# A change to a kernel

A Trainium2 kernel in raw Bass. Each change is traced through the code before it is run; then its result is given, and at the end why.

## The inputs

From the reference program:

~~~python
kernel_name = 'mk_xattn_ffn_d1_seqx_r8_95a137'
~~~

The reference program's inputs, by name, type and shape:

~~~text
x: float32 [4, 256, 128]
ctx_1024: float32 [4, 64, 128]
L0_xattn_Wq: float32 [128, 1024]
L0_xattn_Wk: float32 [128, 1024]
L0_xattn_Wv: float32 [128, 1024]
L0_xattn_Wo: float32 [1024, 128]
L0_ffn_router_w: float32 [32, 128]
L0_ffn_expert_weights: float32 [32, 128, 128]
~~~

## The kernel

This version passes the check below. Parts that the changes do not touch are left out, as marked.

~~~python
from contextlib import ExitStack
import numpy as np
import concourse.bass as bass
from concourse import mybir
F32 = mybir.dt.float32
F32R = mybir.dt.float32r
U32 = mybir.dt.uint32
ALU = mybir.AluOpType
ACT = mybir.ActivationFunctionType
AX = mybir.AxisListType
P = 128
B, N, D = 4, 256, 128
M = 64
H, DH = 16, 64
E = 32
NT = B * N // P
TB = N // P
C = H * DH // P
BANK = 512
EB = BANK // D
EC = E // EB
EPS = 1e-5
WARM_UP = 8
SCALE = DH ** -0.5
ND, NA = 4, 4
DVE_MERGED = 3
def dve_chunks(j):
    return (2, 3, 6, 7) if j < NT - 1 else (1, 3, 5, 7)
SUMMED_BY_PE = 2
FB = 4
def of_k(b):
    return [("K", b, half) for half in range(2)]
def of_v(b):
    return [("V", b, half) for half in range(2)]
def of_g(b):
    return [("G", b, half, head) for half in range(2) for head in range(2)]
def of_u(b):
    return [("U", b, half) for half in range(2)]
def of_f(j, *chunks):
    return [("F", j, c) for c in chunks] if 0 <= j < NT else []
JOBS = [job for step in (
    of_k(0), of_g(0), of_v(0), of_u(0), of_k(2), of_v(2), of_u(1), of_g(2), of_u(2),
    of_f(0, 0, 1, 2, 3, 4, 5, 6, 7), of_u(3),
    *(of_f(j, 0, 1, 2, 3, 4, 5, 6, 7) for j in range(1, NT))) for job in step]
PLACE = {job: n for n, job in enumerate(JOBS)}
FILLS = [job for job in JOBS if job[0] != "F"]
def by_act(f):
    return f[0] in "VUG" or (f[0] == "K" and f[2] == 0)
def by_dve(f):
    return f[0] in "VG" or (f[0] == "K" and f[2] == 1)
def act_fills(n):
    return sum(by_act(f) for f in FILLS[:n])
def dve_fills(n):
    return sum(by_dve(f) for f in FILLS[:n])
def filled(what, b):
    return FILLS.index((what, b // 2 * 2, 1, 1) if what == "G" else (what, b, 1)) + 1
def build(nc, x, xT, ctxT, wk, wqT, wv, wo, rwT, we, ident_d, iota_d, out):
    with ExitStack() as ctx:
        def sb(name, shape, dt=F32):
            return ctx.enter_context(nc.sbuf_tensor(name, shape, dt))
        def sem(name):
            return ctx.enter_context(nc.semaphore(name))
# ... lines 63 to 66 left out
        wq_sb = sb("wq_sb", [P, C, P])
# ... lines 68 to 77 left out
        kt = sb("kt", [P, C, B, M])
        vt_bd = sb("vt_bd", [P, C, B, 2 * M])
        g_hi = sb("g_hi", [P, B, H * M], F32R)
        g_lo = sb("g_lo", [P, B, H * M], F32R)
        u_sb = sb("u_sb", [P, B, C, D])
        wq_sum = sb("wq_sum", [P, C])
        wq_mean = sb("wq_mean", [P, C])
# ... lines 85 to 122 left out
        sim = ctx.enter_context(nc.psum_tensor("sim", [P, 2 * BANK], F32))
        attn_ps, misc_ps, *slot_ps = [
            ctx.enter_context(nc.psum_tensor(n, [P, BANK], F32))
# ... lines 126 to 133 left out
        zeroed = sem("zeroed")
        zeros_ready = sem("zeros_ready")
        fill_ready = sem("fill_ready")
        fill_act = sem("fill_act")
        fill_dve = sem("fill_dve")
# ... lines 139 to 142 left out
        wq_mean_done = sem("wq_mean_done")
        wq_ready = [sem("wq0_ready"), sem("wq1_ready")]
# ... lines 145 to 188 left out
        def in_dve(k):
            return k // EC * ND + sum(c < k % EC for c in dve_chunks(k // EC))
        def banks_of_pool(j):
            return NA - SUMMED_BY_PE * (j == NT - 1)
        def in_act(k):
            return k - in_dve(k)
        def bank_of(job):
            return slot_ps[PLACE[job] % FB]
        def centre_wq(engine, wait_ge, n):
            w = slice(n * C // 2, (n + 1) * C // 2)
            wait_ge(wq_mean_done, n + 1)
            engine.tensor_tensor(wq_sb[:, w, :], wq_sb[:, w, :],
                                 wq_mean[:, w].unsqueeze(2).broadcast_to([P, C // 2, D]),
                                 ALU.subtract).then_inc(wq_ready[n], 1)
        def g_pair(g, job):
            _, b, half, head = job
            return g[:, b:b + 2, half * BANK:(half + 1) * BANK].rearrange("p b (c h k) -> p b c h k", c=4, h=2)[:, :, :, head, :]
        def g_bank(ps):
            return ps[:, :].rearrange("p (c b k) -> p b c k", c=4, b=2)
        def steps():
            for i in range(2, NT + 2):
                yield (i, *(0 <= i - d < NT for d in range(2)))
        @block.sync
        def _(sp):
            sp.dma_start(ctx_t[:, :, :], ctxT).then_inc(ld["ctx"], 16)
            for n in range(2):
                w = slice(n * C // 2, (n + 1) * C // 2)
                sp.dma_start(wq_sb[:, w, :], wqT[:, w, :]).then_inc(ld[f"wq{n}"], 16)
                if n == 0:
                    w = slice(H * DH // 2, H * DH)
                    sp.dma_start(wk_sb[:, w], wk[:, w]).then_inc(ld["wk1"], 16)
            sp.dma_start(xin_t[:, 0:4, :], xT[:, 0:4, :]).then_inc(ld["xT0"], 16)
            sp.dma_start(x_in[:, 0:4, :], x[:, 0:4, :]).then_inc(ld["x0"], 16)
            sp.dma_start(wv_sb[:, :], wv).then_inc(ld["wv"], 16)
            sp.dma_start(wo_sb[:, :, :], wo).then_inc(ld["wo"], 16)
            sp.dma_start(ident[:, :], ident_d).then_inc(ld["ident"], 16)
            sp.dma_start(xin_t[:, 4:8, :], xT[:, 4:8, :]).then_inc(ld["xT1"], 16)
            sp.dma_start(x_in[:, 4:8, :], x[:, 4:8, :]).then_inc(ld["x1"], 16)
            sp.dma_start(iota[:, :], iota_d).then_inc(ld["iota"], 16)
            sp.dma_start(rw_sb[:, :], rwT).then_inc(ld["rw"], 16)
            for n in range(4):
                w = slice(n * E * D // 4, (n + 1) * E * D // 4)
                sp.dma_start(we_sb[:, w], we[:, w]).then_inc(ld[f"we{n}"], 16)
            for j in range(NT):
                sp.wait_ge(o_ready, j + 1)
                sp.dma_start(out[:, j, :], o_sb[:, j, :]).then_inc(out_stored, 16)
            sp.wait_ge(out_stored, 16 * NT)
        @block.tensor
        def _(pe):
            taken = iter(JOBS)
            def take(job):
                assert next(taken) == job, job
                n = PLACE[job] - FB
                if n < 0:
                    return
                before = JOBS[n]
                if before[0] != "F":
                    f = FILLS.index(before) + 1
                    if by_act(before):
                        pe.wait_ge(fill_act, act_fills(f))
                    if by_dve(before):
                        pe.wait_ge(fill_dve, dve_fills(f))
                elif before[2] in dve_chunks(before[1]):
                    pe.wait_ge(acc_step, EB * in_dve(EC * before[1] + before[2] + 1))
                else:
                    pe.wait_ge(act_weighed, in_act(EC * before[1] + before[2] + 1))
            def fill_k(b, half):
                take(("K", b, half))
                if b == 0:
                    if half == 0:
                        pe.wait_ge(ld["ctx"], 16)
                    pe.wait_ge(ld[f"wk{half}"], 16)
                ps = bank_of(("K", b, half))
                for q in range(4):
                    c = 4 * half + q
                    mm = nc.tensor.matmul(ps[:, q * P:(q + 1) * P], wk_sb[:, c * P:(c + 1) * P], ctx_t[:, b:b + 2, :],
                                          start=True, stop=True)
                mm.then_inc(fill_ready, 1)
            def fill_g(b, half):
                take(("G", b, half, 0))
                take(("G", b, half, 1))
                k = FILLS.index(("K", b, half)) + 1
                pe.wait_ge(fill_act, act_fills(k))
                pe.wait_ge(fill_dve, dve_fills(k))
                if b == 0:
                    pe.wait_ge(wq_ready[half], 1)
                for q in range(4):
                    c = 4 * half + q
                    for head in range(2):
                        rows = slice(head * DH, (head + 1) * DH)
                        mm = nc.tensor.matmul(bank_of(("G", b, half, head))[:, q * P:(q + 1) * P],
                                              wq_sb[rows, c, :], kt[rows, c, b:b + 2, :], start=True, stop=True)
                        if q == 3:
                            mm.then_inc(fill_ready, 1)
            def fill_v(b, half):
                take(("V", b, half))
                if b == 0 and half == 0:
                    pe.wait_ge(ld["wv"], 16)
                ps = bank_of(("V", b, half))
                for q in range(4):
                    c = 4 * half + q
                    mm = nc.tensor.matmul(ps[:, q * P:(q + 1) * P], wv_sb[:, c * P:(c + 1) * P], ctx_t[:, b:b + 2, :],
                                          start=True, stop=True)
                mm.then_inc(fill_ready, 1)
            def fill_u(b, half):
                take(("U", b, half))
                v = FILLS.index(("V", b // 2 * 2, half)) + 1
                pe.wait_ge(fill_act, act_fills(v))
                pe.wait_ge(fill_dve, dve_fills(v))
                if b == 0:
                    pe.wait_ge(ld["wo"], 16)
                ps = bank_of(("U", b, half))
                for q in range(4):
                    c = 4 * half + q
                    mm = nc.tensor.matmul(ps[:, q * P:(q + 1) * P], vt_bd[:, c, b, :], wo_sb[:, c, :],
                                          start=True, stop=True)
                mm.then_inc(fill_ready, 1)
            def scores(i):
                b = i // TB
                if i:
                    pe.wait_ge(shifted, i)
                if i % TB == 0:
                    pe.wait_ge(fill_dve, dve_fills(filled("G", b)))
                if i % 4 == 0:
                    pe.wait_ge(xin_lo_ready, i // 4 + 1)
                for s in range(2):
                    w = slice(s * BANK, (s + 1) * BANK)
                    nc.tensor.matmul(sim[:, w], xin_hi[:, i, :], g_hi[:, b, w], start=True, stop=False)
                    nc.tensor.matmul(sim[:, w], xin_hi[:, i, :], g_lo[:, b, w], start=False, stop=False)
                    mm = nc.tensor.matmul(sim[:, w], xin_lo[:, i, :], g_hi[:, b, w], start=False, stop=True)
                mm.then_inc(sim_ready, 1)
            def turn_attn(i, half):
                if half == 0:
                    pe.wait_ge(norm_done, i + 1)
                if 2 * i + half >= 1:
                    pe.wait_ge(attnT_copied, 2 * i + half)
                for q in range(4):
                    c = 4 * half + q
                    mm = nc.tensor.transpose(attn_ps[:, q * P:(q + 1) * P],
                                             prob[:, i % 2, 2 * c:2 * c + 2, :], ident[:, :])
                mm.then_inc(attnT_ready, 1)
            def attend(i):
                pe.wait_ge(attnT_copied, 2 * i + 2)
                if i:
                    pe.wait_ge(w_ready, i)
                if i % TB == 0:
                    pe.wait_ge(fill_act, act_fills(filled("U", i // TB)))
                for c in range(C):
                    mm = nc.tensor.matmul(av_ps, at[:, i % 2, c, :], u_sb[:, i // TB, c, :],
                                          start=(c == 0), stop=(c == C - 1))
                mm.then_inc(av_ready, 1)
            def turn_xn(i):
                pe.wait_ge(xn_ready, i + 1)
                nc.tensor.transpose(xnT_ps, xn[:, i % 2, :], ident[:, :]).then_inc(xnT_ready, 1)
            def router(i):
                pe.wait_ge(xt_split, i + 1)
                if i == 0:
                    pe.wait_ge(ld["rw"], 16)
                nc.tensor.matmul(logits_ps, xt[:, i % 2, :], rw_sb[:, :], start=True, stop=True).then_inc(logits_ready, 1)
            def ffn(j, *chunks):
                if not 0 <= j < NT:
                    return
                for c in chunks:
                    take(("F", j, c))
                    if c == 0:
                        pe.wait_ge(xt_split, j + 1)
                    if j == 0 and c % 2 == 0:
                        pe.wait_ge(we_lo_ready, c // 2 + 1)
                    o = bank_of(("F", j, c))[:, :]
                    w = slice(c * BANK, (c + 1) * BANK)
                    nc.tensor.matmul(o, xt_hi[:, j % 2, :], we_hi[:, w], start=True, stop=False)
                    nc.tensor.matmul(o, xt_hi[:, j % 2, :], we_lo[:, w], start=False, stop=False)
                    nc.tensor.matmul(o, xt_lo[:, j % 2, :], we_hi[:, w], start=False,
                                     stop=True).then_inc(ffn_ready, 1)
            def sum_banks():
                for n in range(NA * NT - SUMMED_BY_PE, NA * NT):
                    pe.wait_ge(act_weighed, n + 1)
                    for q in range(EB):
                        mm = nc.tensor.matmul(attn_ps[:, 0:D], ident[:, :], abuf[n % len(abuf)][:, q * D:(q + 1) * D],
                                              start=(n == NA * NT - SUMMED_BY_PE and q == 0),
                                              stop=(n == NA * NT - 1 and q == EB - 1))
                mm.then_inc(banks_summed, 1)
            pe.wait_ge(zeros_ready, 1)
            for _ in range(WARM_UP):
                nc.tensor.matmul(slot_ps[0][:, 0:P], zeros[:, :], zeros[:, :], start=True, stop=True)
            fill_k(0, 0)
            fill_k(0, 1)
            fill_g(0, 0)
            fill_g(0, 1)
            fill_v(0, 0)
            fill_v(0, 1)
            scores(0)
            fill_u(0, 0)
            fill_u(0, 1)
            fill_k(2, 0)
            fill_k(2, 1)
            fill_v(2, 0)
            fill_v(2, 1)
            scores(1)
            turn_attn(0, 0)
            fill_u(1, 0)
            turn_attn(0, 1)
            fill_u(1, 1)
            attend(0)
            fill_g(2, 0)
            fill_g(2, 1)
            turn_xn(0)
            fill_u(2, 0)
            router(0)
            fill_u(2, 1)
            turn_attn(1, 0)
            for i, tile0, tile1 in steps():
                if tile0:
                    scores(i)
                if tile1:
                    turn_attn(i - 1, 1)
                ffn(i - 2, 0)
                if tile1:
                    attend(i - 1)
                ffn(i - 2, 1, 2, 3, 4)
                if tile1:
                    turn_xn(i - 1)
                ffn(i - 2, 5)
                if tile1:
                    router(i - 1)
                ffn(i - 2, 6)
                if tile0:
                    turn_attn(i, 0)
                ffn(i - 2, 7)
                if i == 2:
                    fill_u(3, 0)
                    fill_u(3, 1)
            sum_banks()
        @block.vector
        def _(dve):
            def mean_wq(n):
                w = slice(n * C // 2, (n + 1) * C // 2)
                dve.wait_ge(ld[f"wq{n}"], 16)
                nc.vector.tensor_reduce(wq_sum[:, w], wq_sb[:, w, :], AX.X, ALU.add).then_inc(wq_summed, 1)
                dve.wait_ge(wq_summed, n + 1)
                nc.vector.tensor_scalar(wq_mean[:, w], wq_sum[:, w], 1.0 / D, None, ALU.mult).then_inc(wq_mean_done, 1)
            def variance_1(q):
                dve.wait_ge(ld[f"x{q}"], 16)
                for t in range(4 * q, 4 * q + 4):
                    nc.vector.bn_stats(st1[:, t, :], x_in[:, t, :]).then_inc(stats1, 1)
                for t in range(4 * q, 4 * q + 4):
                    dve.wait_ge(stats1, 4 * q + t + 1)
                    nc.vector.bn_aggr(mv1[:, t, :], st1[:, t, :]).then_inc(stats1, 1)
                dve.wait_ge(stats1, 8 * q + 8)
                nc.vector.tensor_scalar(ve1[:, 4 * q:4 * q + 4], mv1[:, 4 * q:4 * q + 4, 1], EPS, SCALE ** -2,
                                        ALU.add, ALU.mult).then_inc(ve1_ready, 1)
            def rest_x(q):
                dve.wait_ge(xin_hi_ready, q + 1)
                t = slice(4 * q, 4 * q + 4)
                nc.vector.tensor_tensor(xin_lo[:, t, :], xin_t[:, t, :], xin_hi[:, t, :].bitcast(F32),
                                        ALU.subtract).then_inc(xin_lo_ready, 1)
            def max_of(i):
                dve.wait_ge(sim_ready, i + 1)
                nc.vector.tensor_reduce(nmax[:, i % 2, :], sim[:, :].rearrange("p (h k) -> p h k", h=H),
                                        AX.X, ALU.max, negate=True).then_inc(nmax_done, 1)
            def shift(i):
                dve.wait_ge(nmax_done, i + 1)
                if i >= 2:
                    dve.wait_ge(attnT_ready, 2 * (i - 1))
                nc.vector.tensor_tensor(prob[:, i % 2, :, :], sim[:, :].rearrange("p (h k) -> p h k", h=H),
                                        nmax[:, i % 2, :].unsqueeze(2).broadcast_to([P, H, M]),
                                        ALU.add).then_inc(shifted, 1)
            def sum_of(i):
                dve.wait_ge(exp_done, i + 1)
                nc.vector.tensor_reduce(psum_h[:, i % 2, :], prob[:, i % 2, :, :], AX.X, ALU.add).then_inc(sum_done, 1)
            def sum_inverse(i):
                dve.wait_ge(sum_done, i + 1)
                if i >= 2:
                    dve.wait_ge(norm_done, i - 1)
                nc.vector.reciprocal(rsum_h[:, i % 2, :], psum_h[:, i % 2, :]).then_inc(rsum_ready, 1)
            def residual(i):
                dve.wait_ge(av_ready, i + 1)
                nc.vector.tensor_tensor(x1[:, i, :], av_ps, x_in[:, i, :], ALU.add).then_inc(x1_done, 1)
            def stats_2(i):
                dve.wait_ge(x1_done, i + 1)
                nc.vector.bn_stats(st2[:, i, :], x1[:, i, :]).then_inc(stats2, 1)
            def aggregate_2(i):
                dve.wait_ge(stats2, 2 * i + 1)
                nc.vector.bn_aggr(mv2[:, i, :], st2[:, i, :]).then_inc(stats2, 1)
            def variance_2(i):
                dve.wait_ge(stats2, 2 * i + 2)
                nc.vector.tensor_scalar(ve2[:, i:i + 1], mv2[:, i, 1:2], EPS, None, ALU.add).then_inc(ve2_ready, 1)
            def shift_2(i):
                dve.wait_ge(rstd2_ready, i + 1)
                nc.vector.tensor_scalar(shift2[:, i:i + 1], mv2[:, i, 0:1], rstd2[:, i:i + 1], -1.0,
                                        ALU.mult, ALU.mult).then_inc(shift2_ready, 1)
            def rest_xt(i):
                dve.wait_ge(xt_hi_ready, i + 1)
                if i >= 2:
                    dve.wait_ge(ffn_ready, EC * (i - 1))
                nc.vector.tensor_tensor(xt_lo[:, i % 2, :], xnT_ps, xt_hi[:, i % 2, :].bitcast(F32),
                                        ALU.subtract).then_inc(xt_split, 1)
            def top_values(i):
                dve.wait_ge(logits_copied, i + 1)
                nc.vector.max(top8[:, i % 2, :], lg[:, i % 2, :]).then_inc(top_done, 1)
# ... lines 489 to 491 left out
            def top_places(i):
                nc.vector.max_index(idx8[:, i % 2, :], top8[:, i % 2, :], lg[:, i % 2, :]).then_inc(idx_done, 1)
# ... lines 494 to 500 left out
            def weight_scale(i):
                dve.wait_ge(el_ready, i + 1)
                nc.vector.reciprocal(er[:, i % 2, :], es[:, i % 2, :]).then_inc(er_done, 1)
            def weights(i):
                p = i % 2
                dve.wait_ge(er_done, i + 1)
                dve.wait_ge(m12_done, i + 1)
                if i >= 2:
                    dve.wait_ge(act_weighed, NA * (i - 1))
                nc.vector.scalar_tensor_tensor(wt[:, p, :], el_ps, er[:, p, 0:1], m12[:, p, :],
                                               ALU.mult, ALU.mult).then_inc(w_ready, 1)
            def choose(i):
                top_values(i)
                minus_top(i)
                top_places(i)
                mark_places(i)
            def weigh(j, c, *quarters):
                if not 0 <= j < NT:
                    return
                k = EC * j + c
                for q in quarters:
                    n = EB * in_dve(k) + q
                    first = n - EB * in_dve(EC * j)
                    if q == 0:
                        dve.wait_ge(ffn_ready, k + 1)
                    if first == 0:
                        dve.wait_ge(w_ready, j + 1)
                        if j >= 2:
                            dve.wait_ge(acc_merged, j - 1)
                    if first >= 2:
                        dve.wait_ge(acc_step, n - 1)
                    y = bank_of(("F", j, c))[:, q * D:(q + 1) * D]
                    w = wt[:, j % 2, EB * c + q:EB * c + q + 1]
                    if first == 1:
                        ins = nc.vector.tensor_scalar(acc[:, j % 2, 1, :], y, w, None, ALU.mult)
                    else:
                        chain = acc[:, j % 2, n % 2, :]
                        before = x1[:, j, :] if first == 0 else chain
                        ins = nc.vector.scalar_tensor_tensor(chain, y, w, before, ALU.mult, ALU.add)
                    ins.then_inc(acc_step, 1)
            def merge(j):
                dve.wait_ge(folded, 2 * j + 2)
                dve.wait_ge(acc_step, EB * ND * (j + 1) - 1)
                nc.vector.tensor_tensor(psum2[:, 1, :], psum2[:, 0, :], acc[:, j % 2, 0, :],
                                        ALU.add).then_inc(acc_merged, 1)
                dve.wait_ge(acc_step, EB * ND * (j + 1))
                rest = acc[:, j % 2, 1, :]
                if j == NT - 1:
                    dve.wait_ge(banks_summed, 1)
                    nc.vector.tensor_tensor(pfold[:, 0:D], attn_ps[:, 0:D], rest, ALU.add).then_inc(half_merged, 1)
                    dve.wait_ge(half_merged, 1)
                    rest = pfold[:, 0:D]
                dve.wait_ge(acc_merged, j + 1)
                nc.vector.tensor_tensor(o_sb[:, j, :], psum2[:, 1, :], rest, ALU.add).then_inc(o_ready, 1)
            def fill(*job):
                what, b, half = job[:3]
                n = FILLS.index(job)
                ps = bank_of(job)
                c = slice(4 * half, 4 * half + 4)
                if what == "K":
                    dve.wait_ge(fill_ready, n + 1)
                    nc.vector.tensor_copy(kt[:, c, b:b + 2, :], ps[:, :].rearrange("p (c b k) -> p c b k", c=4, b=2)
                                          ).then_inc(fill_dve, 1)
                elif what == "V":
                    dve.wait_ge(fill_ready, n + 1)
                    nc.vector.tensor_copy(vt_bd[M:P, c, b:b + 2, M:2 * M],
                                          ps[M:P, :].rearrange("p (c b k) -> p c b k", c=4, b=2)
                                          ).then_inc(fill_dve, 1)
                else:
                    dve.wait_ge(fill_act, act_fills(n + 1))
                    nc.vector.tensor_tensor(g_pair(g_lo, job), g_bank(ps), g_pair(g_hi, job).bitcast(F32),
                                            ALU.subtract).then_inc(fill_dve, 1)
            def round_experts(n):
                dve.wait_ge(ld[f"we{n}"], 16)
                w = slice(n * E * D // 4, (n + 1) * E * D // 4)
                nc.vector.tensor_copy(we_hi[:, w], we_sb[:, w]).then_inc(we_hi_ready, 1)
            nc.vector.memset(zeros[:, :], 0.0).then_inc(zeros_ready, 1)
            nc.vector.memset(vt_bd[M:P, :, :, 0:M], 0.0)
            mean_wq(0)
            centre_wq(nc.vector, dve.wait_ge, 0)
            mean_wq(1)
            fill("K", 0, 1)
            variance_1(0)
            rest_x(0)
            for job in of_g(0) + of_v(0):
                fill(*job)
            max_of(0)
            shift(0)
            variance_1(1)
            fill("K", 2, 1)
            round_experts(0)
            sum_of(0)
            sum_inverse(0)
            fill("V", 2, 0)
            fill("V", 2, 1)
            max_of(1)
            shift(1)
            residual(0)
            stats_2(0)
            aggregate_2(0)
            variance_2(0)
            round_experts(1)
            shift_2(0)
            for job in of_g(2):
                fill(*job)
            rest_xt(0)
            sum_of(1)
            sum_inverse(1)
            dve.wait_ge(ld["iota"], 16)
            choose(0)
            weight_scale(0)
            weights(0)
            round_experts(2)
            for i, tile0, tile1 in steps():
                if i > 2:
                    weigh(i - 3, 7, 0, 1, 2, 3)
                if NT - DVE_MERGED < i - 2 < NT:
                    merge(i - 3)
                if tile0:
                    max_of(i)
                    shift(i)
                if i == 2:
                    round_experts(3)
                if tile1:
                    residual(i - 1)
                    stats_2(i - 1)
                    aggregate_2(i - 1)
                    variance_2(i - 1)
                if tile0:
                    sum_of(i)
                    sum_inverse(i)
                if tile1:
                    shift_2(i - 1)
                weigh(i - 2, dve_chunks(i - 2)[0], 0, 1, 2, 3)
                if tile1:
                    rest_xt(i - 1)
                weigh(i - 2, dve_chunks(i - 2)[1], 0, 1)
                if tile1:
                    choose(i - 1)
                weigh(i - 2, dve_chunks(i - 2)[1], 2, 3)
                if tile1:
                    weight_scale(i - 1)
                    weights(i - 1)
                weigh(i - 2, dve_chunks(i - 2)[2], 0, 1, 2, 3)
                if i == 2:
                    rest_x(1)
            weigh(NT - 1, 7, 0, 1, 2, 3)
            merge(NT - 1)
        @block.scalar
        def _(act):
            w = slice(0, H * DH // 2)
            act.dma_start(wk_sb[:, w], wk[:, w]).then_inc(ld["wk0"], 16)
            def round_x(q):
                act.wait_ge(ld[f"xT{q}"], 16)
                nc.scalar.activation(xin_hi[:, 4 * q:4 * q + 4, :], xin_t[:, 4 * q:4 * q + 4, :],
                                     ACT.Copy).then_inc(xin_hi_ready, 1)
            def exponentials(i):
                act.wait_ge(shifted, i + 1)
                act.wait_ge(rstd1_ready, i // 4 + 1)
                nc.scalar.activation(prob[:, i % 2, :, :], prob[:, i % 2, :, :], ACT.Exp,
                                     scale=rstd1[:, i:i + 1]).then_inc(exp_done, 1)
            def copy_attnT(i, half):
                act.wait_ge(attnT_ready, 2 * i + half + 1)
                if i >= 2:
                    act.wait_ge(av_ready, i - 1)
                nc.scalar.activation(at[:, i % 2, 4 * half:4 * half + 4, :],
                                     attn_ps[:, :].rearrange("p (c n) -> p c n", c=4),
                                     ACT.Copy).then_inc(attnT_copied, 1)
            def apply_norm_2(i):
                act.wait_ge(shift2_ready, i + 1)
                if i >= 2:
                    act.wait_ge(xnT_ready, i - 1)
                nc.scalar.activation(xn[:, i % 2, :], x1[:, i, :], ACT.Identity, bias=shift2[:, i:i + 1],
                                     scale=rstd2[:, i:i + 1]).then_inc(xn_ready, 1)
            def copy_xnT(i):
                act.wait_ge(xnT_ready, i + 1)
                if i >= 2:
                    act.wait_ge(xt_split, i - 1)
                    act.wait_ge(logits_ready, i - 1)
                    act.wait_ge(ffn_ready, EC * (i - 1))
                nc.scalar.activation(xt[:, i % 2, :], xnT_ps, ACT.Copy).then_inc(xt_ready, 1)
                nc.scalar.activation(xt_hi[:, i % 2, :], xnT_ps, ACT.Copy).then_inc(xt_hi_ready, 1)
            def copy_logits(i):
                act.wait_ge(logits_ready, i + 1)
                if i >= 2:
                    act.wait_ge(idx_done, i - 1)
                nc.scalar.activation(lg[:, i % 2, :], logits_ps, ACT.Copy).then_inc(logits_copied, 1)
            def router_exp(i):
                act.wait_ge(ntop_ready, i + 1)
                act.wait_ge(logits_copied, i + 1)
                if i:
                    act.wait_ge(w_ready, i)
                nc.scalar.activation(el_ps, lg[:, i % 2, :], ACT.Exp, bias=ntop[:, i % 2, 0:1],
                                     accum_out=es[:, i % 2, 0:1]).then_inc(el_ready, 1)
            def weigh(j, c):
                if not 0 <= j < NT:
                    return
                k = EC * j + c
                n = in_act(k)
                act.wait_ge(ffn_ready, k + 1)
                act.wait_ge(w_ready, j + 1)
                if n >= len(abuf):
                    before = n - len(abuf)
                    act.wait_ge(pool_added, (NA - 1) * (before // NA) + max(before % NA, 1))
                for q in range(EB):
                    e = EB * c + q
                    ins = nc.scalar.activation(abuf[n % len(abuf)][:, q * D:(q + 1) * D],
                                               bank_of(("F", j, c))[:, q * D:(q + 1) * D], ACT.Copy,
                                               scale=wt[:, j % 2, e:e + 1])
                ins.then_inc(act_weighed, 1)
            def fill(*job):
                what, b, half = job[:3]
                n = FILLS.index(job)
                ps = bank_of(job)
                c = slice(4 * half, 4 * half + 4)
                if job == ("V", 0, 0):
                    act.wait_ge(zeroed, 2)
                act.wait_ge(fill_ready, n + 1)
                if what == "K":
                    ins = nc.scalar.activation(kt[:, c, b:b + 2, :], ps[:, :].rearrange("p (c b k) -> p c b k", c=4, b=2),
                                               ACT.Copy)
                elif what == "V":
                    ins = nc.scalar.activation(vt_bd[0:M, c, b:b + 2, 0:M],
                                               ps[0:M, :].rearrange("p (c b k) -> p c b k", c=4, b=2), ACT.Copy)
                elif what == "G":
                    ins = nc.scalar.activation(g_pair(g_hi, job), g_bank(ps), ACT.Copy)
                else:
                    ins = nc.scalar.activation(u_sb[:, b, c, :], ps[:, :].rearrange("p (c d) -> p c d", c=4), ACT.Copy)
                ins.then_inc(fill_act, 1)
            act.wait_ge(zeroed, 1)
            nc.scalar.activation(warm[:, :], mhalf[:, 0:1], ACT.Exp)
            fill("K", 0, 0)
            round_x(0)
            for job in of_g(0) + of_v(0):
                fill(*job)
            fill("U", 0, 0)
            fill("U", 0, 1)
            fill("K", 2, 0)
            exponentials(0)
            fill("V", 2, 0)
            fill("V", 2, 1)
            exponentials(1)
            copy_attnT(0, 0)
            fill("U", 1, 0)
            copy_attnT(0, 1)
            fill("U", 1, 1)
            fill("G", 2, 0, 0)
            fill("G", 2, 0, 1)
            apply_norm_2(0)
            fill("G", 2, 1, 0)
            fill("G", 2, 1, 1)
            copy_xnT(0)
            fill("U", 2, 0)
            copy_logits(0)
            router_exp(0)
            fill("U", 2, 1)
            copy_attnT(1, 0)
            round_x(1)
            for i, tile0, tile1 in steps():
                if tile1:
                    copy_attnT(i - 1, 1)
                weigh(i - 2, 0)
                if tile0:
                    exponentials(i)
                if i - 2 < NT - 1:
                    weigh(i - 2, 1)
                else:
                    weigh(i - 2, 2)
                if tile1:
                    apply_norm_2(i - 1)
                    copy_xnT(i - 1)
                weigh(i - 2, 4)
                if tile1:
                    copy_logits(i - 1)
                    router_exp(i - 1)
                if tile0:
                    copy_attnT(i, 0)
                if i - 2 < NT - 1:
                    weigh(i - 2, 5)
                else:
                    weigh(i - 2, 6)
                if i == 2:
                    fill("U", 3, 0)
                    fill("U", 3, 1)
        @block.gpsimd
        def _(pool):
            nc.gpsimd.memset(mhalf[:, :], -0.5).then_inc(zeroed, 1)
            pool.wait_ge(zeroed, 1)
            def rstd_1(q):
                pool.wait_ge(ve1_ready, q + 1)
                nc.gpsimd.tensor_tensor(rstd1[:, 4 * q:4 * q + 4], ve1[:, 4 * q:4 * q + 4], mhalf[:, 0:4],
                                        ALU.pow).then_inc(rstd1_ready, 1)
            def rest_experts(n):
                pool.wait_ge(we_hi_ready, n + 1)
                w = slice(n * E * D // 4, (n + 1) * E * D // 4)
                nc.gpsimd.tensor_tensor(we_lo[:, w], we_sb[:, w], we_hi[:, w].bitcast(F32),
                                        ALU.subtract).then_inc(we_lo_ready, 1)
            def normalise_probs(i):
                pool.wait_ge(rsum_ready, i + 1)
                nc.gpsimd.tensor_tensor(prob[:, i % 2, :, :], prob[:, i % 2, :, :],
                                        rsum_h[:, i % 2, :].unsqueeze(2).broadcast_to([P, H, M]),
                                        ALU.mult).then_inc(norm_done, 1)
            def rstd_2(i):
                pool.wait_ge(ve2_ready, i + 1)
                nc.gpsimd.tensor_tensor(rstd2[:, i:i + 1], ve2[:, i:i + 1], mhalf[:, 0:1],
                                        ALU.pow).then_inc(rstd2_ready, 1)
            def add(j, c):
                n = in_act(EC * j + c)
                m = n % NA
                if m >= banks_of_pool(j):
                    return
                pool.wait_ge(act_weighed, n + 1)
                if m == 1:
                    before = abuf[(n - 1) % len(abuf)]
                else:
                    pool.wait_ge(pool_added, (NA - 1) * j + m - 1)
                    before = pacc[:, m % 2, :]
                nc.gpsimd.tensor_tensor(pacc[:, (m + 1) % 2, :], before, abuf[n % len(abuf)],
                                        ALU.add).then_inc(pool_added, 1)
            def fold(j):
                banks = banks_of_pool(j)
                pool.wait_ge(pool_added, (NA - 1) * j + banks - 1)
                a = pacc[:, banks % 2, :]
                nc.gpsimd.tensor_tensor(pfold[:, :], a[:, 0:2 * D], a[:, 2 * D:4 * D], ALU.add).then_inc(folded, 1)
                pool.wait_ge(folded, 2 * j + 1)
                if j > NT - DVE_MERGED:
                    pool.wait_ge(acc_merged, j)
                nc.gpsimd.tensor_tensor(psum2[:, 0, :], pfold[:, 0:D], pfold[:, D:2 * D], ALU.add).then_inc(folded, 1)
            def merge(j):
                pool.wait_ge(acc_step, EB * ND * (j + 1))
                nc.gpsimd.tensor_tensor(psum2[:, 1, :], acc[:, j % 2, 0, :], acc[:, j % 2, 1, :], ALU.add).then_inc(acc_merged, 1)
                pool.wait_ge(acc_merged, j + 1)
                pool.wait_ge(folded, 2 * j + 2)
                nc.gpsimd.tensor_tensor(o_sb[:, j, :], psum2[:, 0, :], psum2[:, 1, :], ALU.add).then_inc(o_ready, 1)
            def finish(j):
                fold(j)
                if j < NT - DVE_MERGED:
                    merge(j)
            nc.gpsimd.memset(vt_bd[0:M, :, :, M:2 * M], 0.0).then_inc(zeroed, 1)
            pool.wait_ge(zeroed, 2)
            centre_wq(nc.gpsimd, pool.wait_ge, 1)
            rstd_1(0)
            normalise_probs(0)
            rest_experts(0)
            rstd_2(0)
            rstd_1(1)
            rest_experts(1)
            normalise_probs(1)
            rest_experts(2)
            for i, tile0, tile1 in steps():
                if i > 2:
                    add(i - 3, 5)
                    finish(i - 3)
                if tile1:
                    rstd_2(i - 1)
                if i == 2:
                    rest_experts(3)
                if tile0:
                    normalise_probs(i)
                if i - 2 < NT - 1:
                    add(i - 2, 1)
                    add(i - 2, 4)
            add(NT - 1, 2)
            finish(NT - 1)
_OUT = (B, N, D)
def kernel(**inputs):
    import concourse.bacc as _bacc
    from concourse.bass_utils import run_bass_kernel_spmd as _run
    a = {k: np.asarray(v) for k, v in inputs.items()}
    laid = {
# ... lines 871 to 880 left out
        "iota": np.tile(np.arange(E, dtype=np.float32), (P, 1)),
# ... lines 882 to 884 left out
    for name, v in laid.items():
        v = np.ascontiguousarray(v)
        arrays[f"in_{name}"] = v
        args.append(nc.dram_tensor(f"in_{name}", v.shape, mybir.dt.from_np(v.dtype), kind="ExternalInput").ap())
    args.append(nc.dram_tensor("out_0", (P, NT, D), F32, kind="ExternalOutput").ap())
# ... lines 890 to 894 left out
~~~

## The check

Each version is built for the chip and then run in the instruction-level simulator with its race detector on. The run must end, and the outputs must be finite and agree with the reference within bounds. A version can fail by a data race, a semaphore race, a deadlock, NaN or inf, wrong values, a read of memory that it has not written, or a refusal by the build. The simulator fills memory that was never written with NaN and refuses most reads of bytes that still belong to an earlier tile.

## Change 1, to the kernel above

~~~diff
--- before.py
+++ after.py
@@ -39,15 +39,16 @@
 def of_f(j, *chunks):
     return [("F", j, c) for c in chunks] if 0 <= j < NT else []
 JOBS = [job for step in (
-    of_k(0), of_g(0), of_v(0), of_u(0), of_k(2), of_v(2), of_u(1), of_g(2), of_u(2),
-    of_f(0, 0, 1, 2, 3, 4, 5, 6, 7), of_u(3),
-    *(of_f(j, 0, 1, 2, 3, 4, 5, 6, 7) for j in range(1, NT))) for job in step]
+    of_k(0), of_g(0)[:2], of_v(0)[:1], of_g(0)[2:], of_v(0)[1:], of_u(0), of_k(2), of_v(2), of_u(1), of_u(2),
+    of_f(0, 0, 1, 2, 3, 4, 5, 6, 7), of_g(2),
+    of_f(1, 0, 1, 2, 3, 4, 5, 6, 7), of_u(3),
+    *(of_f(j, 0, 1, 2, 3, 4, 5, 6, 7) for j in range(2, NT))) for job in step]
 PLACE = {job: n for n, job in enumerate(JOBS)}
 FILLS = [job for job in JOBS if job[0] != "F"]
 def by_act(f):
-    return f[0] in "VUG" or (f[0] == "K" and f[2] == 0)
+    return True
 def by_dve(f):
-    return f[0] in "VG" or (f[0] == "K" and f[2] == 1)
+    return f[0] == "G"
 def act_fills(n):
     return sum(by_act(f) for f in FILLS[:n])
 def dve_fills(n):
@@ -194,12 +195,6 @@
             return k - in_dve(k)
         def bank_of(job):
             return slot_ps[PLACE[job] % FB]
-        def centre_wq(engine, wait_ge, n):
-            w = slice(n * C // 2, (n + 1) * C // 2)
-            wait_ge(wq_mean_done, n + 1)
-            engine.tensor_tensor(wq_sb[:, w, :], wq_sb[:, w, :],
-                                 wq_mean[:, w].unsqueeze(2).broadcast_to([P, C // 2, D]),
-                                 ALU.subtract).then_inc(wq_ready[n], 1)
         def g_pair(g, job):
             _, b, half, head = job
             return g[:, b:b + 2, half * BANK:(half + 1) * BANK].rearrange("p b (c h k) -> p b c h k", c=4, h=2)[:, :, :, head, :]
@@ -374,50 +369,53 @@
             fill_k(0, 0)
             fill_k(0, 1)
             fill_g(0, 0)
+            fill_v(0, 0)
             fill_g(0, 1)
-            fill_v(0, 0)
             fill_v(0, 1)
             scores(0)
             fill_u(0, 0)
             fill_u(0, 1)
             fill_k(2, 0)
             fill_k(2, 1)
+            scores(1)
             fill_v(2, 0)
             fill_v(2, 1)
-            scores(1)
             turn_attn(0, 0)
             fill_u(1, 0)
             turn_attn(0, 1)
             fill_u(1, 1)
             attend(0)
-            fill_g(2, 0)
-            fill_g(2, 1)
+            fill_u(2, 0)
+            turn_attn(1, 0)
+            fill_u(2, 1)
             turn_xn(0)
-            fill_u(2, 0)
-            router(0)
-            fill_u(2, 1)
-            turn_attn(1, 0)
+            turn_attn(1, 1)
             for i, tile0, tile1 in steps():
                 if tile0:
                     scores(i)
-                if tile1:
-                    turn_attn(i - 1, 1)
+                if i == 2:
+                    router(0)
                 ffn(i - 2, 0)
                 if tile1:
                     attend(i - 1)
-                ffn(i - 2, 1, 2, 3, 4)
+                ffn(i - 2, 1, 2, 3)
                 if tile1:
                     turn_xn(i - 1)
-                ffn(i - 2, 5)
+                ffn(i - 2, 4)
                 if tile1:
                     router(i - 1)
-                ffn(i - 2, 6)
+                ffn(i - 2, 5, 6)
                 if tile0:
                     turn_attn(i, 0)
                 ffn(i - 2, 7)
                 if i == 2:
+                    fill_g(2, 0)
+                    fill_g(2, 1)
+                if i == 3:
                     fill_u(3, 0)
                     fill_u(3, 1)
+                if tile0:
+                    turn_attn(i, 1)
             sum_banks()
         @block.vector
         def _(dve):
@@ -427,6 +425,12 @@
                 nc.vector.tensor_reduce(wq_sum[:, w], wq_sb[:, w, :], AX.X, ALU.add).then_inc(wq_summed, 1)
                 dve.wait_ge(wq_summed, n + 1)
                 nc.vector.tensor_scalar(wq_mean[:, w], wq_sum[:, w], 1.0 / D, None, ALU.mult).then_inc(wq_mean_done, 1)
+            def centre_wq(n):
+                w = slice(n * C // 2, (n + 1) * C // 2)
+                dve.wait_ge(wq_mean_done, n + 1)
+                nc.vector.tensor_tensor(wq_sb[:, w, :], wq_sb[:, w, :],
+                                        wq_mean[:, w].unsqueeze(2).broadcast_to([P, C // 2, D]),
+                                        ALU.subtract).then_inc(wq_ready[n], 1)
             def variance_1(q):
                 dve.wait_ge(ld[f"x{q}"], 16)
                 for t in range(4 * q, 4 * q + 4):
@@ -557,94 +561,77 @@
                 n = FILLS.index(job)
                 ps = bank_of(job)
                 c = slice(4 * half, 4 * half + 4)
-                if what == "K":
-                    dve.wait_ge(fill_ready, n + 1)
-                    nc.vector.tensor_copy(kt[:, c, b:b + 2, :], ps[:, :].rearrange("p (c b k) -> p c b k", c=4, b=2)
-                                          ).then_inc(fill_dve, 1)
-                elif what == "V":
-                    dve.wait_ge(fill_ready, n + 1)
-                    nc.vector.tensor_copy(vt_bd[M:P, c, b:b + 2, M:2 * M],
-                                          ps[M:P, :].rearrange("p (c b k) -> p c b k", c=4, b=2)
-                                          ).then_inc(fill_dve, 1)
-                else:
-                    dve.wait_ge(fill_act, act_fills(n + 1))
-                    nc.vector.tensor_tensor(g_pair(g_lo, job), g_bank(ps), g_pair(g_hi, job).bitcast(F32),
-                                            ALU.subtract).then_inc(fill_dve, 1)
+                dve.wait_ge(fill_act, act_fills(n + 1))
+                nc.vector.tensor_tensor(g_pair(g_lo, job), g_bank(ps), g_pair(g_hi, job).bitcast(F32),
+                                        ALU.subtract).then_inc(fill_dve, 1)
             def round_experts(n):
                 dve.wait_ge(ld[f"we{n}"], 16)
                 w = slice(n * E * D // 4, (n + 1) * E * D // 4)
                 nc.vector.tensor_copy(we_hi[:, w], we_sb[:, w]).then_inc(we_hi_ready, 1)
             nc.vector.memset(zeros[:, :], 0.0).then_inc(zeros_ready, 1)
-            nc.vector.memset(vt_bd[M:P, :, :, 0:M], 0.0)
-            mean_wq(0)
-            centre_wq(nc.vector, dve.wait_ge, 0)
-            mean_wq(1)
-            fill("K", 0, 1)
+            for n in range(2):
+                mean_wq(n)
+                centre_wq(n)
+            rest_x(0)
             variance_1(0)
-            rest_x(0)
-            for job in of_g(0) + of_v(0):
+            for job in of_g(0):
                 fill(*job)
             max_of(0)
             shift(0)
-            variance_1(1)
-            fill("K", 2, 1)
             round_experts(0)
             sum_of(0)
             sum_inverse(0)
-            fill("V", 2, 0)
-            fill("V", 2, 1)
+            round_experts(1)
             max_of(1)
             shift(1)
+            round_experts(2)
             residual(0)
             stats_2(0)
             aggregate_2(0)
             variance_2(0)
-            round_experts(1)
-            shift_2(0)
-            for job in of_g(2):
-                fill(*job)
-            rest_xt(0)
             sum_of(1)
             sum_inverse(1)
+            shift_2(0)
+            round_experts(3)
+            rest_xt(0)
             dve.wait_ge(ld["iota"], 16)
             choose(0)
             weight_scale(0)
             weights(0)
-            round_experts(2)
             for i, tile0, tile1 in steps():
-                if i > 2:
-                    weigh(i - 3, 7, 0, 1, 2, 3)
-                if NT - DVE_MERGED < i - 2 < NT:
-                    merge(i - 3)
                 if tile0:
                     max_of(i)
                     shift(i)
-                if i == 2:
-                    round_experts(3)
                 if tile1:
                     residual(i - 1)
                     stats_2(i - 1)
                     aggregate_2(i - 1)
                     variance_2(i - 1)
+                if i > 2:
+                    weigh(i - 3, 7, 2, 3)
+                if NT - DVE_MERGED < i - 2 < NT:
+                    merge(i - 3)
+                if tile1:
+                    shift_2(i - 1)
                 if tile0:
                     sum_of(i)
                     sum_inverse(i)
                 if tile1:
-                    shift_2(i - 1)
+                    rest_xt(i - 1)
                 weigh(i - 2, dve_chunks(i - 2)[0], 0, 1, 2, 3)
-                if tile1:
-                    rest_xt(i - 1)
-                weigh(i - 2, dve_chunks(i - 2)[1], 0, 1)
+                weigh(i - 2, dve_chunks(i - 2)[1], 0, 1, 2, 3)
                 if tile1:
                     choose(i - 1)
-                weigh(i - 2, dve_chunks(i - 2)[1], 2, 3)
-                if tile1:
                     weight_scale(i - 1)
                     weights(i - 1)
                 weigh(i - 2, dve_chunks(i - 2)[2], 0, 1, 2, 3)
+                weigh(i - 2, 7, 0, 1)
                 if i == 2:
+                    variance_1(1)
                     rest_x(1)
-            weigh(NT - 1, 7, 0, 1, 2, 3)
+                    for job in of_g(2):
+                        fill(*job)
+            weigh(NT - 1, 7, 2, 3)
             merge(NT - 1)
         @block.scalar
         def _(act):
@@ -714,14 +701,15 @@
                 ps = bank_of(job)
                 c = slice(4 * half, 4 * half + 4)
                 if job == ("V", 0, 0):
-                    act.wait_ge(zeroed, 2)
+                    act.wait_ge(zeroed, 3)
                 act.wait_ge(fill_ready, n + 1)
                 if what == "K":
                     ins = nc.scalar.activation(kt[:, c, b:b + 2, :], ps[:, :].rearrange("p (c b k) -> p c b k", c=4, b=2),
                                                ACT.Copy)
                 elif what == "V":
-                    ins = nc.scalar.activation(vt_bd[0:M, c, b:b + 2, 0:M],
-                                               ps[0:M, :].rearrange("p (c b k) -> p c b k", c=4, b=2), ACT.Copy)
+                    for rows, keys in ((slice(0, M), slice(0, M)), (slice(M, P), slice(M, 2 * M))):
+                        ins = nc.scalar.activation(vt_bd[rows, c, b:b + 2, keys],
+                                                   ps[rows, :].rearrange("p (c b k) -> p c b k", c=4, b=2), ACT.Copy)
                 elif what == "G":
                     ins = nc.scalar.activation(g_pair(g_hi, job), g_bank(ps), ACT.Copy)
                 else:
@@ -730,58 +718,67 @@
             act.wait_ge(zeroed, 1)
             nc.scalar.activation(warm[:, :], mhalf[:, 0:1], ACT.Exp)
             fill("K", 0, 0)
+            fill("K", 0, 1)
             round_x(0)
-            for job in of_g(0) + of_v(0):
-                fill(*job)
+            fill("G", 0, 0, 0)
+            fill("G", 0, 0, 1)
+            fill("V", 0, 0)
+            fill("G", 0, 1, 0)
+            fill("G", 0, 1, 1)
+            fill("V", 0, 1)
             fill("U", 0, 0)
             fill("U", 0, 1)
+            exponentials(0)
             fill("K", 2, 0)
-            exponentials(0)
+            fill("K", 2, 1)
             fill("V", 2, 0)
             fill("V", 2, 1)
-            exponentials(1)
             copy_attnT(0, 0)
             fill("U", 1, 0)
             copy_attnT(0, 1)
+            exponentials(1)
             fill("U", 1, 1)
-            fill("G", 2, 0, 0)
-            fill("G", 2, 0, 1)
+            fill("U", 2, 0)
             apply_norm_2(0)
-            fill("G", 2, 1, 0)
-            fill("G", 2, 1, 1)
+            copy_attnT(1, 0)
+            fill("U", 2, 1)
             copy_xnT(0)
-            fill("U", 2, 0)
+            copy_attnT(1, 1)
             copy_logits(0)
             router_exp(0)
-            fill("U", 2, 1)
-            copy_attnT(1, 0)
-            round_x(1)
             for i, tile0, tile1 in steps():
-                if tile1:
-                    copy_attnT(i - 1, 1)
                 weigh(i - 2, 0)
                 if tile0:
                     exponentials(i)
+                if i == 2:
+                    round_x(1)
+                if tile1:
+                    apply_norm_2(i - 1)
                 if i - 2 < NT - 1:
                     weigh(i - 2, 1)
                 else:
                     weigh(i - 2, 2)
                 if tile1:
-                    apply_norm_2(i - 1)
                     copy_xnT(i - 1)
                 weigh(i - 2, 4)
                 if tile1:
                     copy_logits(i - 1)
-                    router_exp(i - 1)
-                if tile0:
-                    copy_attnT(i, 0)
                 if i - 2 < NT - 1:
                     weigh(i - 2, 5)
                 else:
                     weigh(i - 2, 6)
+                if tile0:
+                    copy_attnT(i, 0)
+                if tile1:
+                    router_exp(i - 1)
                 if i == 2:
+                    for job in of_g(2):
+                        fill(*job)
+                if i == 3:
                     fill("U", 3, 0)
                     fill("U", 3, 1)
+                if tile0:
+                    copy_attnT(i, 1)
         @block.gpsimd
         def _(pool):
             nc.gpsimd.memset(mhalf[:, :], -0.5).then_inc(zeroed, 1)
@@ -832,36 +829,36 @@
                 pool.wait_ge(acc_merged, j + 1)
                 pool.wait_ge(folded, 2 * j + 2)
                 nc.gpsimd.tensor_tensor(o_sb[:, j, :], psum2[:, 0, :], psum2[:, 1, :], ALU.add).then_inc(o_ready, 1)
-            def finish(j):
-                fold(j)
-                if j < NT - DVE_MERGED:
-                    merge(j)
             nc.gpsimd.memset(vt_bd[0:M, :, :, M:2 * M], 0.0).then_inc(zeroed, 1)
             pool.wait_ge(zeroed, 2)
-            centre_wq(nc.gpsimd, pool.wait_ge, 1)
+            nc.gpsimd.memset(vt_bd[M:P, :, :, 0:M], 0.0).then_inc(zeroed, 1)
+            pool.wait_ge(zeroed, 3)
             rstd_1(0)
             normalise_probs(0)
             rest_experts(0)
             rstd_2(0)
-            rstd_1(1)
             rest_experts(1)
             normalise_probs(1)
             rest_experts(2)
             for i, tile0, tile1 in steps():
                 if i > 2:
                     add(i - 3, 5)
-                    finish(i - 3)
+                    fold(i - 3)
                 if tile1:
                     rstd_2(i - 1)
+                if 0 <= i - 3 < NT - DVE_MERGED:
+                    merge(i - 3)
                 if i == 2:
                     rest_experts(3)
                 if tile0:
                     normalise_probs(i)
+                if i == 2:
+                    rstd_1(1)
                 if i - 2 < NT - 1:
                     add(i - 2, 1)
                     add(i - 2, 4)
             add(NT - 1, 2)
-            finish(NT - 1)
+            fold(NT - 1)
 _OUT = (B, N, D)
 def kernel(**inputs):
     import concourse.bacc as _bacc
~~~

### Trace

1. The diff in order.
 - `JOBS`: G(0) and V(0) interleave, G(2) moves behind the eight F(0) jobs, U(3) behind F(1). Touches `PLACE`, `FILLS` and the four `slot_ps` banks.
 - `by_act` becomes always true and `by_dve` only G: counts of `fill_act`, `fill_dve`.
 - `centre_wq` moves wholly to DVE: `wq_sb`, `wq_ready`.
 - PE order: `scores(1)`, `turn_attn`, `router`, `fill_g(2, ...)`, `fill_u(3, ...)` move.
 - DVE: K and V fills go, the `vt_bd` memset goes, `weigh(..., 7, ...)` is split into quarters 0,1 and 2,3 of two trips, G(2) fills move into trip i = 2.
 - ACT: all K fills, both halves of V, wait `zeroed >= 3`, reordered.
 - Pool: third memset, `fold` and `merge` separated, `rstd_1(1)` moved.

2. Places. K(0) takes 0,1; G(0,0,*) 2,3; V(0,0) 4; G(0,1,*) 5,6; V(0,1) 7; U(0) 8,9; K(2) 10,11; V(2) 12,13; U(1) 14,15; U(2) 16,17; F(0,0..7) 18 to 25; G(2,0,0), G(2,0,1), G(2,1,0), G(2,1,1) 26 to 29; F(1) 30 to 37; U(3) 38,39. Does the PE issue in this order, as `assert next(taken) == job` demands? The prologue runs k, k, g, v, g, v, u, u, k, k, v, v, u(1), u(1), u(2), u(2). Trip 2 issues chunks 0; 1,2,3; 4; 5,6; 7; then G(2). Trip 3 issues F(1), then U(3). The orders agree.

3. `vt_bd`. Who zeroes `vt_bd[M:P, :, :, 0:M]` now? Pool, with `.then_inc(zeroed, 1)` after `pool.wait_ge(zeroed, 2)`, so the count reaches 3. ACT's `act.wait_ge(zeroed, 3)` stands before the V(0,0) copies. Both diagonal halves are then written by ACT, with the increment on the second; the Trainium skill gives ScalarE a strict FIFO queue. PE's `fill_u` waits `act_fills(v)`, which counts that increment. ACT may read PSUM and Pool only touches SBUF here. Closed.

4. `kt` and `wq_sb`. K(0,1) is copied by ACT as its second fill; `fill_g(0, 1)` waits `act_fills(2)` = 2 and `wq_ready[1]`. DVE's `centre_wq(1)` waits `wq_mean_done >= 2` before its write in place. `dve_fills(k)` is 0 for K(0), a wait met at once, and no longer needed there. Closed.

5. Start-up ordering. DVE goes through G(0), `max_of(0)`, `shift(0)`, `sum_of(0)`. ACT reaches `exponentials(0)` after U(0,1); PE reaches `scores(1)` after K(2,1), waiting `shifted >= 1`. `exponentials(1)` stands after `copy_attnT(0, 1)`; that needs `turn_attn(0, 1)`, which needs `norm_done >= 1` and `attnT_copied >= 1`. Pool's first `normalise_probs(0)` waits on `rsum_ready` from DVE, which does not depend on `exponentials(1)`. No cycle.

6. Tile 0's second part. `attend(0)` waits `attnT_copied >= 2` and U(0). DVE's `residual(0)`, `sum_of(1)`, `shift_2(0)` follow; `rstd_2(0)` on Pool precedes `normalise_probs(1)`, and its `ve2_ready` comes before `sum_of(1)`. PE runs `turn_attn(1, 0)`, U(2,1), `turn_xn(0)`, `turn_attn(1, 1)`; ACT runs `apply_norm_2(0)`, `copy_attnT(1, 0)`, U(2,1), `copy_xnT(0)`, `copy_attnT(1, 1)`, a matching order. `router(0)` comes after `scores(2)`, which needs only `shifted >= 2`. The misc bank passes through `xt_split` before `router(0)` and through `w_ready` before `attend(1)`. Parts of `choose` (`minus_top`, `mark_places`) are left out and not relied on.

7. Trip i = 2 up to chunk 7. Slots: F(0,4) needs F(0,0) weighed, F(0,5) needs F(0,1), both by ACT. F(0,6) needs F(0,2): `acc_step >= 4 * in_dve(3)` = 4. F(0,7) needs F(0,3): `acc_step >= 8`. DVE weighs chunk 2 then 3 (8 steps) before `choose(1)`, so PE passes 6 and 7. `choose(1)` needs `copy_logits(1)`, after ACT's chunk 4 and PE's `router(1)`, which precedes chunk 5. `weight_scale(1)` needs `router_exp(1)`, after ACT's chunk 5 and `copy_attnT(2, 0)`; PE issues `turn_attn(2, 0)` after chunk 6, with `norm_done >= 3` from Pool. This portion moves on.

8. End of trip 2 on DVE. `weigh(0, 6, 0,1,2,3)` brings `acc_step` to 12. `weigh(i - 2, 7, 0, 1)` brings it to 14. `variance_1(1)` and `rest_x(1)` wait on loads and on `round_x(1)`, which ACT has issued. Then `for job in of_g(2): fill(*job)`.

9. Can PE provide all four G(2) banks by then? `take` looks four places back. G(2,0,0) at 26 recalls F(0,4): ACT, `in_act(5)` = 3. G(2,0,1) recalls F(0,5): 4. These pass, ACT having weighed chunks 0, 1, 4, 5. The `fill_g(2, 0)` matmuls run, ACT and DVE fill both banks.
 G(2,1,0) at 28 recalls F(0,6), in `dve_chunks(0)` = (2, 3, 6, 7): `acc_step >= 12`, met.
 G(2,1,1) at 29 recalls F(0,7): `pe.wait_ge(acc_step, EB * in_dve(EC * before[1] + before[2] + 1))`, that is 4 * in_dve(8) = 4 * 4 = 16.

10. Who supplies steps 15 and 16? Only `weigh(i - 3, 7, 2, 3)` on DVE, in trip i = 3, after `max_of(3)`, `shift(3)` and `residual(2)`. In DVE program order that is behind the `fill` of G(2,1,0) and G(2,1,1). `fill_g` makes both takes before any matmul of the half, so PE stops before writing G(2,1,0) as well. ACT's fill of G(2,1,0) waits `fill_ready`, which never comes; DVE's waits `dve.wait_ge(fill_act, act_fills(n + 1))`, which never comes. `acc_step` stays at 14 and PE waits for 16. The cycle is PE, ACT, DVE, PE, with nothing data-dependent in it.

11. Remaining places. U(3) at 38 and 39 recalls F(1,4) and F(1,5), weighed by ACT, so no similar cycle. F(1,0..3) recall the G(2) jobs through `fill_act` and `fill_dve`, also unreachable now. Later `fold` and `merge` on Pool and the last trip are never reached with complete data. `scores(4)` waits for G(2), as it must.

12. Weighing. No earlier fault appeared in steps 3 to 7. The cycle of step 10 arises on every schedule, near the end of trip 2, before any tile is stored. The forecast is a hang: PE at `acc_step >= 16`, DVE at the third G(2) fill with `acc_step` at 14.

Verdict before the run: it deadlocks (chance of passing: 2 in 100).

### Result

The version deadlocked.

~~~text
DeadlockException: Deadlock detected!
simulate(): machine quiescent with 12 timeline(s) still parked — deadlock:
  Core 0: PE waits for DVE, DVE waits for ACT, ACT waits for PE.
  Core 0: PE is stuck at I-342 (EventSemaphore, just before kernel.py:274): acc_step (Sem166) is 14 and must be >= 16. DVE I-994 (TensorScalarPtr, kernel.py:543) would add 1, but comes 9 instructions after I-977, where DVE is stuck; 113 more instructions would add to it.
  Core 0: DVE is stuck at I-977 (TensorTensor, kernel.py:565): fill_act (Sem122) is 20 and must be >= 21. ACT I-1600 (Activation, kernel.py:714) would add 1, but ACT is stuck at it; 3 more instructions would add to it.
  Core 0: ACT is stuck at I-1600 (Activation, kernel.py:714): fill_ready (Sem121) is 20 and must be >= 21. PE I-349 (Matmult, kernel.py:274) would add 1, but comes 7 instructions after I-342, where PE is stuck; 3 mor
~~~

## Trying a fix

Step 10 found it: PE waits for `acc_step` 16 and sees 14, DVE waits for `fill_act` 21, ACT for `fill_ready` 21, both at 20. The repair must supply steps 15 and 16 before DVE's G(2) fills.

~~~diff
--- before.py
+++ after.py
@@ -608,5 +608,5 @@
                     aggregate_2(i - 1)
                     variance_2(i - 1)
-                if i > 2:
+                if i > 3:
                     weigh(i - 3, 7, 2, 3)
                 if NT - DVE_MERGED < i - 2 < NT:
@@ -628,4 +628,5 @@
                 weigh(i - 2, 7, 0, 1)
                 if i == 2:
+                    weigh(i - 2, 7, 2, 3)
                     variance_1(1)
                     rest_x(1)
~~~

DVE reaches `acc_step` 16 with only chunk 7 needed, which PE issues before `fill_g(2, 0)`. Quarters keep their order, so every `acc_step` count stays exact, and `i > 3` avoids weighing tile 0 twice. The later recalls, such as F(2,1) of F(1,7) and F(3,3) of F(2,7), are served before DVE depends on PE again. What remains is a race or cycle in the reordered later trips that the hang hid, or one in left-out lines; passing is likely. Chance of passing: 88 in 100.

The patched version passed the check.

The run confirms that the patch cures the hang; a chip did not run it. The patch gives up the late quarters for tile 0, so DVE finishes chunk 7 before `max_of(3)`. "The repair must supply steps 15 and 16 before DVE's G(2) fills" is too strict: supplied between the second and third fills they would also free PE. "Served before DVE depends on PE again" is also false: in trips 4 and 5 the late quarters of F(1,7) and F(2,7) stand behind `max_of(i)` and `residual(i - 1)` on DVE. These wait for PE, but only for `scores(i)` and `attend(i - 1)`, which PE issues before F(2,1) and F(3,3), so there is no cycle. The order in `JOBS` is another place to mend.

## Why change 1 failed

The rule comes from the code: `take` makes each job wait until the job `FB` places earlier has been drained from its bank, so that drain may not stand, on its engine, behind anything that waits for work which PE issues after that wait. The new job's own drain is such a thing. Here it is also the drain of G(2,1,0), because `fill_g` makes both takes before any matmul of the half. In the starting kernel the only fills behind F(0) were U(3), which recalled ACT's chunks 4 and 5.

A chip would hang too (not run): the Trainium skill on debugging hangs names unsatisfiable semaphore waits as a cause.

The trace in hindsight. The forecast of a hang was right, and steps 9 and 10 decided it.

Step 6 is false where it says `scores(2)` "needs only `shifted >= 2`". Since `i % TB` is 0 there, it also waits for `fill_dve` >= `dve_fills(filled("G", 1))`, which is 4; the four G(0) fills meet it, so nothing changes.

The failing run settles that the prologue and trip 2 go as far as the third G(2) fill, which steps 5 to 9 argued. PE, ACT and DVE never reached the trip after it. Pool could run `add(0, 5)` and `fold(0)` of that trip, since these need only ACT's four banks of tile 0, before it stopped at `rstd_2(2)`. So step 11 is false where it says that `fold` is never reached with complete data, which changes nothing in the forecast.

The patched version passed, so the later trips, which the hang had hidden, held no second fault that the check reports once tile 0's last quarters come early. Step 6 named the left-out `minus_top` and `mark_places` without relying on them.

To carry over. When jobs in a rotating-bank list are reordered, find for each moved job the one `FB` places earlier, and check that its drain does not wait, directly or through other engines, for work that PE issues only after the take. The plainest case is a drain that stands behind the moved job's own drain on the same engine. Look again at the jobs that now follow a moved one, since their recalls change too, and especially where that drain has been split across loop trips.
